# Linear attention, layer norms and a block-quantised gated feed-forward

A Trainium2 kernel in raw Bass, and a series of changes to it. Each change is traced through the code, then its result is given.

With D = 256, I = 704, T = 64 tiles and NP = 32 pairs, the kernel runs an attention phase, `first(p)`, over pairs of tiles and then a feed-forward phase, `step(t)`, over single tiles, the two overlapping at `MERGE`. Each engine has its own unrolled program; cross-engine dependencies are carried by named semaphores whose awaited counts are mostly computed from the step. During attention the feed-forward weights lie at the end of `resid`, viewed as `scratch`, and are quantised in 11 chunks of `CW` columns, transposed by the tensor engine and split into high and low F32R parts, while `q_features` fills `resid` from the front. The arena's words are shared by the two phases, and most buffers in it have two slots chosen by parity. Products through `split_product` use three matmuls over high and low parts accumulated in PSUM.

## The inputs

The reference program's inputs, by name, type and shape:

~~~text
L0_attn_x: float32 [8, 1024, 256]
L0_attn_Wq: float32 [256, 256]
L0_attn_bq: float32 [256]
L0_attn_Wk: float32 [256, 256]
L0_attn_bk: float32 [256]
L0_attn_Wv: float32 [256, 256]
L0_attn_bv: float32 [256]
L0_attn_Wo: float32 [256, 256]
L0_attn_bo: float32 [256]
L0_attn_gamma: float32 [256]
L0_attn_beta: float32 [256]
L0_ffn_w_gate: float32 [704, 256]
L0_ffn_w_up: float32 [704, 256]
L0_ffn_w_down: float32 [256, 704]
~~~

## The kernel

This version passes the check below. Parts that the changes do not touch are left out, as marked.

~~~python
from contextlib import ExitStack
import concourse.bass as bass
from concourse import mybir
F32 = mybir.dt.float32
F32R = mybir.dt.float32r
F16 = mybir.dt.float16
BF16 = mybir.dt.bfloat16
U16 = mybir.dt.uint16
ALU = mybir.AluOpType
ACT = mybir.ActivationFunctionType
AX = mybir.AxisListType
P = 128
BLK = 16
HD = 16
EPS_K = 1e-6
EPS_LN = 1e-5
SCALE_MIN = 1e-12
NUDGE = 1.0 + 2.0 ** -21
F16_ONE = 2.0 ** -14
ROUND_HALF = 256.0
ROUND_MASK = 0xFE00
def after(eng, sem, count):
    if count > 0:
        eng.wait_ge(sem, count)
def build(nc, x, Wq, bq, Wk, bk, Wv, bv, Wo, bo, gamma, beta, w_gate, w_up, w_down, out):
    B, S, D = x.shape
    I = w_gate.shape[0]
    KT = D // P
    TPB = S // P
    T = B * TPB
    NP = T // 2
    PPB = TPB // 2
    LAG = 4
    VW = D + I
    VB, VC = VW // BLK, 8
    XC = D // P
    HC = VC - XC
    G0, G1 = 512, I - 512
    RW, RN = 64, VW // 64
    XR = D // RW
# ... lines 41 to 43 left out
    x_plus = nc.dram_tensor("x_plus_scratch", (NP, P, 4 * D), F32, kind="Internal").ap()
    with ExitStack() as ctx:
        def sb(name, shape, dt=F32):
            return ctx.enter_context(nc.sbuf_tensor(name, shape, dt))
        def sem(name):
            return ctx.enter_context(nc.semaphore(name))
# ... lines 50 to 54 left out
        wkv_hi, wkv_lo = (sb(f"wkv_{n}", [P, KT, 2 * D], F32R) for n in ("hi", "lo"))
        wq_hi, wq_lo = (sb(f"wq_{n}", [P, KT, D], F32R) for n in ("hi", "lo"))
        wo_sb = sb("wo_sb", [P, KT, D])
        wgu_hi, wgu_lo = (sb(f"wgu_{n}", [P, KT, 2 * I], F32R) for n in ("hi", "lo"))
        wd_hi, wd_lo = (sb(f"wd_{n}", [P, HC, D], F32R) for n in ("hi", "lo"))
        headmask = sb("headmask", [P, P])
        rows_hi = sb("rows_hi", [2, D + P], F32R)
        rows = sb("rows", [P, D + P], F32R)
        gamma_b, beta_b, bo_b, bv_b = (sb(n, [P, D]) for n in ("gamma_b", "beta_b", "bo_b", "bv_b"))
        bq_c, bq_neg, bq_one = (sb(n, [P, KT]) for n in ("bq_c", "bq_neg", "bq_one"))
        mhalf, mone, eps_k = (sb(n, [P, 1]) for n in ("mhalf", "mone", "eps_k"))
        eps_v = sb("eps_v", [P, 3])
        xs = sb("xs", [P, 2, 2, 2, D])
        lnbuf = sb("lnbuf", [P, 7 * D])
        y1 = lnbuf[:, 0:2 * D].rearrange("p (s d) -> p s d", s=2)
        z1 = lnbuf[:, 2 * D:4 * D].rearrange("p (s d) -> p s d", s=2)
# ... lines 71 to 75 left out
        ARENA = 10200
        arena = sb("arena", [P, ARENA])
        at = [0]
        def take(words):
            at[0] += words
            assert at[0] <= ARENA, at[0]
            return arena[:, at[0] - words:at[0]]
# ... lines 83 to 86 left out
        kf = take(2 * 2 * D).rearrange("p (s n) -> p s n", s=2)
        khat = take(2 * 2 * D).rearrange("p (s n) -> p s n", s=2)
        kvt = take(KT * P).rearrange("p (m d) -> p m d", m=KT)
        qr = take(512)
        qe = take(2 * 512).rearrange("p (s n) -> p s n", s=2)
        ssq, se, seed = (take(64).rearrange("p (s n) -> p s n", s=2) for _ in range(3))
        klog, na, nb, ncb, knorm = (take(32) for _ in range(5))
        w_words = take(3 * 384)
        at[0] = 0
        am = take(2 * RN * 5).rearrange("p (s r c) -> p s r c", s=2, c=5)
        sn, s14, inv = (take(2 * VB).rearrange("p (s n) -> p s n", s=2) for _ in range(3))
        vy = take(2 * VW).rearrange("p (s n) -> p s n", s=2)
        vqb = take(RN * (RW + 2)).bitcast(U16).rearrange("p (s r c) -> p s r c", s=2, c=RW + 2)
        vqc = take(VW).rearrange("p (s n) -> p s n", s=2)
        va = take(2 * VC * P).rearrange("p (s n) -> p s n", s=2)
        gact = take(I)
        h = take(2 * I).rearrange("p (s n) -> p s n", s=2)
        r3 = take(2 * D).rearrange("p (s d) -> p s d", s=2)
        ob = take(2 * 2 * D).rearrange("p (s j d) -> p s j d", s=2, j=2)
        scratch = resid[:, :, :].rearrange("p t d -> p (t d)")
        NW = 2 * I * D // P + D * I // P
        end = T * D
        wraw = scratch[:, end - NW:end]
        CW = 384
        o = end - NW
        wqn = w_words[:, 0:CW].bitcast(F16).rearrange("p (s n) -> p s n", s=2)
        wy = w_words[:, CW:3 * CW].rearrange("p (s n) -> p s n", s=2)
        wkv_st = scratch[:, o - 1536:o - 512].rearrange("p (k n) -> p k n", k=KT)
        wq_st = scratch[:, o - 512:o].rearrange("p (k n) -> p k n", k=KT)
        NB = NW // BLK
        wam, wsn, ws14, winv = (lnbuf[:, i * NB:(i + 1) * NB] for i in range(4))
        rows_st = lnbuf[0:2, 4 * NB:4 * NB + D + P]
        def halves(y):
            return y.bitcast(BF16).rearrange("p (n two) -> p n two", two=2)[:, :, 1]
        def blocks(a):
            return a.rearrange("p (g e) -> p g e", e=BLK)
        def each(a):
            return a.unsqueeze(2).broadcast_to([P, a.shape[1], BLK])
        def lines(a):
            return a.rearrange("p (r c) -> p r c", c=RW)
        xT_hi, xT_lo = (a[:, :].rearrange("p (k n) -> p k n", k=KT) for a in (actT_hi, actT_lo))
        vT_hi, vT_lo = (a[:, :].rearrange("p (s c n) -> p s c n", s=2, c=VC) for a in (actT_hi, actT_lo))
        def f32(a):
            return a.bitcast(F32)
        ps = ctx.enter_context(nc.psum_tensor("banks", [P, 8, 512], F32))
        X_BANK, KV_ACC, KV_BANK, Q_BANK = 0, 1, 2, 6
        G_BANK, U_BANK, GU_BANK, T_BANK, AT_BANK, DN_BANK = 6, 7, 0, 4, 2, (3, 1)
        wk_in, wv_in, wq_in, wffn_in, consts_in, rows_in = (
            sem(n) for n in ("wk_in", "wv_in", "wq_in", "wffn_in", "consts_in", "rows_in"))
        consts_set, small_set, cols_set, mask_s = sem("consts_set"), sem("small_set"), sem("cols_set"), sem("mask")
        watt_hi, watt_lo = sem("watt_hi"), sem("watt_lo")
        rows_zero, rows_st_s, rows_hi_s, rows_lo_s, rows_s = sem("rows_zero"), sem("rows_whole"), sem("rows_hi"), sem("rows_lo"), sem("rows_done")
        w_amax, w_nudged, w_scale_s, w_scaled, w_f16, w_half, w_rounded, w_deq = (
            sem(n) for n in ("w_amax", "w_nudged", "w_scales", "w_scaled", "w_f16", "w_half", "w_rounded", "w_deq"))
        wT_ps, wT_hi, wT_lo = sem("wT_ps"), sem("wT_hi"), sem("wT_lo")
        x_in = [sem(f"x_in{i}") for i in range(PPB)]
        xT_ps, xT_hi_s, xT_lo_s = sem("xT_ps"), sem("xT_hi_done"), sem("xT_lo_done")
        kv_ps, k_exp, k_feat, v_s, k_sq, k_ssq, k_se, k_log, k_seed = (
            sem(n) for n in ("kv_ps", "k_exp", "k_feat", "v_done", "k_sq", "k_ssq", "k_se", "k_log", "k_seed"))
# ... lines 146 to 155 left out
        am_s, sn_s, scale_s, scaled, f16_s, half_s, round_s, deq_s, pad_s = (
            sem(n) for n in ("amax", "nudged", "scales", "scaled", "f16", "half", "rounded", "dequantised", "pad"))
        vT_ps, vT_hi_s, vT_lo_s = sem("vT_ps"), sem("vT_hi"), sem("vT_lo")
        gu_ps, g_act, h_s = sem("gu_ps"), sem("g_act"), sem("h_done")
        dn_ps, r3_s, ob_s = sem("dn_ps"), sem("r3_done"), sem("ob_done")
        stored = [sem(f"stored{i}") for i in range(2)]
        GU_TILES = 2 * I // P
        DW = KT * I
        NCH = NW // CW
        CH = [(c * CW, (c + 1) * CW) for c in range(NCH)]
        WG = []
        for n in range(KT):
            for k0, k1 in ((0, 4), (4, 6)):
                cols = [n * I + k * P for k in range(k0, k1)]
                WG.append((cols, wd_hi[:, k0:k1, n * P:(n + 1) * P], wd_lo[:, k0:k1, n * P:(n + 1) * P]))
        for i0, i1 in ((0, 4), (4, 8), (8, GU_TILES)):
            for k in range(KT):
                cols = [DW + i * D + k * P for i in range(i0, i1)]
                WG.append((cols, wgu_hi[:, k, i0 * P:i1 * P], wgu_lo[:, k, i0 * P:i1 * P]))
        PACE = 2
        WG_STEP = {}
        for g, (cols, _, _) in enumerate(WG):
            ready = PACE * ((max(cols) + P - 1) // CW) + 4
            WG_STEP[max([ready] + [step + 1 for step in WG_STEP])] = g
        def wg_view(g):
            cols, hi, _ = WG[g]
            v = ps[:, X_BANK, 0:len(cols) * P]
            return v if len(hi.shape) == 2 else v.rearrange("p (k n) -> p k n", n=P)
        def wg_chunks(g):
            return (max(WG[g][0]) + P - 1) // CW + 1
        def chunk_at(step):
            return step // PACE if step % PACE == 0 and 0 <= step // PACE < NCH else None
        def there(t):
            return 0 <= t < T
        def pair(p):
            return 0 <= p < NP
        def joint(n):
            return there(n) or there(n - LAG)
        def columns(n):
            return 0 if there(n) else D, VW if there(n - LAG) else D
        def chunks(n):
            return 0 if there(n) else XC, VC if there(n - LAG) else XC
        def bank_chunks(n):
            c0, c1 = chunks(n)
            return [(ps[:, T_BANK + a // 4, a % 4 * P:(a % 4 + b - a) * P].rearrange("p (k n) -> p k n", n=P), a, b)
                    for a, b in ((c0, min(c1, 4)), (4, c1)) if a < b]
        def kv_banks(p):
            return KV_BANK + 2 * (p % 2)
        def aggregated(t):
            return sum(min(max(c, 0), T) for c in (t + 9, t + 7, t - 4))
        def rooted(t):
            return t + 8
        FIRST, LAST = -9, T + 5
        MERGE = NP - 1
        TAIL = 5
# ... lines 211 to 213 left out
            def load_x(p):
                b, r = p // PPB, p % PPB
                sp.dma_start(xin[:, 2 * r:2 * r + 2, :],
                             x_rows[b * P:(b + 1) * P, 2 * r * D:(2 * r + 2) * D]).then_inc(x_in[r], 16)
# ... lines 218 to 254 left out
        def _(pe):
            def split_product(dst, stat, mov, n, begun=False, shared=False):
                for k in range(n):
                    (sh, sl), (mh, ml) = stat(k), mov(k)
                    nc.tensor.matmul(dst, sl, mh, start=(k == 0 and not begun), stop=False, skip_group_check=shared)
                    nc.tensor.matmul(dst, sh, ml, start=False, stop=False, skip_group_check=shared)
                    last = nc.tensor.matmul(dst, sh, mh, start=False, stop=(k == n - 1), skip_group_check=shared)
                return last
# ... lines 263 to 296 left out
            def q_project(u):
# ... lines 298 to 303 left out
                split_product(ps[:, Q_BANK + m, :],
                              lambda k: (wq_hi[:, k, m * P:(m + 1) * P], wq_lo[:, k, m * P:(m + 1) * P]),
                              lambda k: (xT_hi[:, k, c], xT_lo[:, k, c]), KT).then_inc(q_ps, 1)
            def kv_out(b):
                pe.wait_ge(kvt_s, b + 1)
                pe.wait_ge(q_feat, min(4 * b + 5, NP - 1))
                for m in range(KT):
                    last = nc.tensor.matmul(ps[:, Q_BANK, m * D:(m + 1) * D], kvt[:, m, :], wo_sb[:, m, :],
                                            start=True, stop=True)
                last.then_inc(mo_ps, 1)
            def weights_turn(g):
                pe.wait_ge(w_deq, wg_chunks(g))
                after(pe, wT_lo, g)
                for i, c in enumerate(WG[g][0]):
                    last = nc.tensor.transpose(ps[:, X_BANK, i * P:(i + 1) * P], wraw[:, c:c + P], ident[:, :])
                last.then_inc(wT_ps, 1)
            def first(p):
                if pair(p + 1):
                    if p - 1 in WG_STEP:
                        pe.wait_ge(wT_lo, WG_STEP[p - 1] + 1)
                    x_transpose(p + 1)
                if p == 0:
                    pe.wait_ge(watt_lo, 1)
                    pe.wait_ge(rows_s, 2)
                if pair(p):
                    kv_project(p)
# ... lines 330 to 351 left out
            def gate_up(t, part):
                s = t % 2
                if part < 2:
                    after(pe, h_s, 2 * t - 1)
                    c = slice(part * I, part * I + G0)
                    split_product(ps[:, (G_BANK, U_BANK)[part], :], lambda k: (vT_hi[:, s, k, :], vT_lo[:, s, k, :]),
                                  lambda k: (wgu_hi[:, k, c], wgu_lo[:, k, c]), KT).then_inc(gu_ps, 1)
                else:
                    after(pe, h_s, 2 * t)
                    tails = [w[:, :, :].rearrange("p k (w c) -> p k w c", w=2)[:, :, :, G0:I] for w in (wgu_hi, wgu_lo)]
                    split_product(ps[:, GU_BANK, 0:2 * G1].rearrange("p (w c) -> p w c", w=2),
                                  lambda k: (vT_hi[:, s, k, :], vT_lo[:, s, k, :]),
                                  lambda k: (tails[0][:, k, :, :], tails[1][:, k, :, :]), KT).then_inc(gu_ps, 1)
            def turn(n):
                c0, c1 = chunks(n)
                pe.wait_ge(deq_s, n + 1)
                after(pe, vT_lo_s, n)
                for c in range(c0, c1):
                    last = nc.tensor.transpose(ps[:, T_BANK + c // 4, (c % 4) * P:(c % 4 + 1) * P],
                                               va[:, n % 2, c * P:(c + 1) * P], ident[:, :])
                last.then_inc(vT_ps, 1)
            def down(t):
                s = (t + LAG) % 2
                after(pe, r3_s, t - 1)
                split_product(ps[:, DN_BANK[t % 2], 0:D],
                              lambda k: (vT_hi[:, s, XC + k, :], vT_lo[:, s, XC + k, :]),
                              lambda k: (wd_hi[:, k, :], wd_lo[:, k, :]), HC).then_inc(dn_ps, 1)
            def step(t):
                if joint(t):
                    pe.wait_ge(vT_lo_s, t + 1)
                if there(t):
                    gate_up(t, 0)
                    gate_up(t, 1)
                if joint(t + 1):
                    if t + 1 < 2:
                        pe.wait_ge(pad_s, 1)
                    turn(t + 1)
                if there(t):
                    gate_up(t, 2)
                if there(t + 9):
                    attend(t + 9)
                if there(t - LAG):
                    down(t - LAG)
# ... lines 395 to 403 left out
        def _(act):
            act.dma_start(rows_st[:, 0:D], bk.partition_broadcast(2)).then_inc(rows_in, 16)
            act.dma_start(bv_b[:, :], bv.partition_broadcast(P)).then_inc(consts_in, 16)
            act.dma_start(bq_c[:, :], bq.rearrange("(m p) -> p m", p=P), allow_slow_non_contiguous=True).then_inc(consts_in, 16)
# ... lines 408 to 412 left out
            def x_high(p):
                act.wait_ge(xT_ps, p + 1)
                c = slice((p % PPB) * 2 * P, (p % PPB + 1) * 2 * P)
                nc.scalar.activation(xT_hi[:, :, c], ps[:, X_BANK, :].rearrange("p (k n) -> p k n", k=KT),
                                     ACT.Copy).then_inc(xT_hi_s, 1)
            def w_f16_chunk(c):
                a, b = CH[c]
                act.wait_ge(w_scaled, c + 1)
                after(act, w_deq, c - 1)
                nc.scalar.activation(wqn[:, c % 2, :], halves(wy[:, c % 2, :]), ACT.Copy, scale=F16_ONE).then_inc(w_f16, 1)
            def weights_high(g):
                act.wait_ge(wT_ps, g + 1)
                nc.scalar.activation(WG[g][1], wg_view(g), ACT.Copy).then_inc(wT_hi, 1)
            def k_seeds(p):
                act.wait_ge(k_ssq, p + 1)
                after(act, k_norm, p - 1)
                nc.scalar.activation(klog, ssq[:, p % 2, :], ACT.Ln, bias=eps_k[:, :]).then_inc(k_log, 1)
                nc.scalar.activation(se[:, p % 2, :], ssq[:, p % 2, :], ACT.Identity, bias=eps_k[:, :]).then_inc(k_se, 1)
                act.wait_ge(k_log, p + 1)
                nc.scalar.activation(seed[:, p % 2, :], klog, ACT.Exp, scale=-0.5).then_inc(k_seed, 1)
            def q_maps(u):
                act.wait_ge(q_ps, u + 1)
                after(act, q_e, u)
                m = u % KT
                nc.scalar.activation(qr, ps[:, Q_BANK + m, :], ACT.Relu, bias=bq_neg[:, m:m + 1], scale=-1.0).then_inc(q_r, 1)
                act.wait_ge(q_r, u + 1)
                after(act, q_feat, u - 1)
                nc.scalar.activation(qe[:, u % 2, :], qr, ACT.Exp, scale=-1.0).then_inc(q_e, 1)
            def k_exps(p):
                act.wait_ge(kv_ps, p + 1)
                after(act, k_feat, p)
                b = kv_banks(p)
                nc.scalar.activation(kexp, ps[:, b:b + 2, 0:D], ACT.Exp, bias=mone[:, :]).then_inc(k_exp, 1)
            def k_squares(p):
                act.wait_ge(k_feat, p + 1)
                after(act, k_ssq, p)
                nc.scalar.activation(ksq, kf[:, p % 2, :], ACT.Square).then_inc(k_sq, 1)
            def kv_out_copy(b):
                act.wait_ge(mo_ps, b + 1)
                nc.scalar.activation(mo[:, b, :, :], ps[:, Q_BANK, :].rearrange("p (m d) -> p m d", m=KT),
                                     ACT.Copy).then_inc(mo_sb, 1)
            def first(p):
                if pair(p + 1):
                    x_high(p + 1)
                if p == -1:
                    act.wait_ge(rows_st_s, 1)
                    nc.scalar.activation(rows_hi[:, :], rows_st, ACT.Copy).then_inc(rows_hi_s, 1)
                    act.wait_ge(wk_in, 16)
                    act.wait_ge(wv_in, 16)
                    nc.scalar.activation(wkv_hi[:, :, :], wkv_st, ACT.Copy).then_inc(watt_hi, 1)
                    act.wait_ge(wq_in, 16)
                    nc.scalar.activation(wq_hi[:, :, :], wq_st, ACT.Copy).then_inc(watt_hi, 1)
                    act.wait_ge(cols_set, 2)
                    act.wait_ge(small_set, 4)
# ... lines 467 to 470 left out
                if pair(p - 2):
                    q_maps(p - 2)
                if pair(p):
                    k_exps(p)
                if p in WG_STEP:
                    weights_high(WG_STEP[p])
                if chunk_at(p - 2) is not None:
                    w_f16_chunk(chunk_at(p - 2))
                if pair(p):
                    k_squares(p)
            def to_f16(n):
                a, b = columns(n)
                act.wait_ge(scaled, n + 1)
                after(act, round_s, n - 1)
                nc.scalar.activation(vqb[:, n % 2, a // RW:b // RW, 0:RW].bitcast(F16), lines(halves(vy[:, n % 2, a:b])),
                                     ACT.Copy, scale=F16_ONE).then_inc(f16_s, 1)
            def add_half(n):
                a, b = columns(n)
                act.wait_ge(f16_s, n + 1)
                q = vqb[:, n % 2, a // RW:b // RW, 0:RW]
                nc.scalar.activation(q, q, ACT.Copy, bias=ROUND_HALF).then_inc(half_s, 1)
            def high(n):
                act.wait_ge(vT_ps, n + 1)
                parts = bank_chunks(n)
                for view, a, b in parts:
                    nc.scalar.activation(vT_hi[:, n % 2, a:b, :], view, ACT.Copy).then_inc(vT_hi_s, 3 - len(parts))
            def silu(t, part):
                act.wait_ge(gu_ps, 3 * t + (1, 3)[part])
                after(act, h_s, 2 * t + part - 1)
                if part == 0:
                    nc.scalar.activation(gact[:, 0:G0], ps[:, G_BANK, :], ACT.Silu).then_inc(g_act, 1)
                else:
                    nc.scalar.activation(gact[:, G0:I], ps[:, GU_BANK, 0:G1], ACT.Silu).then_inc(g_act, 1)
            def ln1_apply(u, t):
                act.wait_ge(root_s, rooted(t))
                after(act, w1_s, u - 1)
                nc.scalar.activation(z1[:, u % 2, :], y1[:, u % 2, :], ACT.Identity, scale=rstd[:, t % 2, 0:1],
                                     bias=nmr[:, t % 2, 0:1]).then_inc(z1_s, 1)
            def ln2_apply(u, t):
                act.wait_ge(root_s, rooted(t))
                nc.scalar.activation(resid[:, u, :], w1[:, u % 3, :], ACT.Identity, scale=rstd[:, t % 2, 1:2],
                                     bias=nmr[:, t % 2, 1:2]).then_inc(x1_s, 1)
            def ln3_apply(u, t):
                act.wait_ge(root_s, rooted(t))
                if u % 2 == 0:
                    after(act, stored[u // 2 % 2], u // 4 * 16)
                nc.scalar.activation(ob[:, u // 2 % 2, u % 2, :], r3[:, u % 2, :], ACT.Identity, scale=rstd[:, t % 2, 2:3],
                                     bias=nmr[:, t % 2, 2:3]).then_inc(ob_s, 1)
            def step(t):
                if there(t):
                    silu(t, 0)
                if there(t + 7):
                    ln1_apply(t + 7, t)
                if there(t + 5):
                    ln2_apply(t + 5, t)
                if there(t - 6):
                    ln3_apply(t - 6, t)
                if joint(t + 1):
                    high(t + 1)
                if there(t):
                    silu(t, 1)
                if joint(t + 3):
                    to_f16(t + 3)
                    add_half(t + 3)
# ... lines 535 to 542 left out
        @block.vector
        def _(dve):
            nc.vector.memset(mhalf[:, :], -0.5).then_inc(small_set, 1)
            nc.vector.memset(mone[:, :], -1.0).then_inc(small_set, 1)
            nc.vector.memset(eps_k[:, :], EPS_K).then_inc(small_set, 1)
            nc.vector.memset(rows_st[:, D:], 1.0).then_inc(small_set, 1)
            nc.vector.memset(f32(rows[:, :]), 0.0).then_inc(rows_zero, 1)
            nc.vector.memset(eps_v[:, :], EPS_LN).then_inc(mv_set, 1)
            nc.vector.memset(mv[:, :, :, :], 1.0).then_inc(mv_set, 1)
            dve.wait_ge(mv_set, 1)
            nc.vector.memset(eps_v[:, 0:1], EPS_K).then_inc(mv_set, 1)
            def x_low(p):
                dve.wait_ge(xT_hi_s, p + 1)
                c = slice((p % PPB) * 2 * P, (p % PPB + 1) * 2 * P)
                nc.vector.tensor_tensor(xT_lo[:, :, c], ps[:, X_BANK, :].rearrange("p (k n) -> p k n", k=KT),
                                        f32(xT_hi[:, :, c]), ALU.subtract).then_inc(xT_lo_s, 1)
            def scales_of(a, sn_, s14_, inv_, sem_sn, sem_sc, v):
                nc.vector.tensor_scalar(sn_, a, NUDGE / 6.0, SCALE_MIN * NUDGE, ALU.mult, ALU.max).then_inc(sem_sn, 1)
                nc.vector.tensor_scalar(s14_, a, 1.0 / 6.0 / F16_ONE, SCALE_MIN / F16_ONE, ALU.mult, ALU.max)
                dve.wait_ge(sem_sn, v)
                nc.vector.reciprocal(inv_, sn_).then_inc(sem_sc, 1)
            def w_scales(c):
                g = slice(CH[c][0] // BLK, CH[c][1] // BLK)
                dve.wait_ge(wffn_in, 5 * 16)
                nc.vector.tensor_reduce(wam[:, g], blocks(wraw[:, CH[c][0]:CH[c][1]]), AX.X, ALU.max,
                                        apply_absolute_value=True).then_inc(w_amax, 1)
                dve.wait_ge(w_amax, c + 1)
                scales_of(wam[:, g], wsn[:, g], ws14[:, g], winv[:, g], w_nudged, w_scale_s, c + 1)
            def w_round(c):
                dve.wait_ge(w_f16, c + 1)
                q = wqn[:, c % 2, :].bitcast(U16)
                nc.vector.tensor_scalar(q, q, ROUND_HALF, None, ALU.add).then_inc(w_half, 1)
                dve.wait_ge(w_half, c + 1)
                nc.vector.tensor_scalar(q, q, ROUND_MASK, None, ALU.bitwise_and).then_inc(w_rounded, 1)
            def weights_low(g):
                dve.wait_ge(wT_hi, g + 1)
                nc.vector.tensor_tensor(WG[g][2], wg_view(g), f32(WG[g][1]), ALU.subtract).then_inc(wT_lo, 1)
            def q_features(u):
                g, m = u // KT, u % KT
                dve.wait_ge(q_e, u + 1)
                nc.vector.scalar_tensor_tensor(out=resid[:, 4 * g:4 * g + 4, m * P:(m + 1) * P],
                                               in0=ps[:, Q_BANK + m, :].rearrange("p (j n) -> p j n", n=P),
                                               scalar=bq_one[:, m:m + 1],
                                               in1=qe[:, u % 2, :].rearrange("p (j n) -> p j n", n=P),
                                               op0=ALU.add, op1=ALU.max).then_inc(q_feat, 1)
            def k_features(p):
                dve.wait_ge(k_exp, p + 1)
                after(dve, k_hat, p - 1)
                b = kv_banks(p)
                nc.vector.scalar_tensor_tensor(out=kf[:, p % 2, :].rearrange("p (j c) -> p j c", j=2), in0=kexp, scalar=1.0,
                                               in1=ps[:, b:b + 2, 0:D], op0=ALU.min, op1=ALU.max).then_inc(k_feat, 1)
            def v_bias(p):
                after(dve, kv_acc, p - 2)
                b = kv_banks(p)
                nc.vector.tensor_tensor(vb[:, p % 3, :, :], ps[:, b:b + 2, D:2 * D],
                                        bv_b[:, :].unsqueeze(1).broadcast_to([P, 2, D]), ALU.add).then_inc(v_s, 1)
            def k_sums(p):
                dve.wait_ge(k_sq, p + 1)
                after(dve, k_seed, p - 1)
                after(dve, k_se, p - 1)
                nc.vector.tensor_reduce(ssq[:, p % 2, :], ksq.rearrange("p (g e) -> p g e", e=HD), AX.X,
                                        ALU.add).then_inc(k_ssq, 1)
            def mask_heads(b):
                dve.wait_ge(kv_acc, PPB * (b + 1))
                after(dve, mo_ps, b)
                nc.vector.tensor_tensor(kvt, ps[:, KV_ACC, 0:KT * P].rearrange("p (m d) -> p m d", m=KT),
                                        headmask[:, :].unsqueeze(1).broadcast_to([P, KT, P]), ALU.mult).then_inc(kvt_s, 1)
            def first(p):
                if pair(p + 1):
                    x_low(p + 1)
                if p == -1:
                    dve.wait_ge(rows_hi_s, 1)
                    dve.wait_ge(rows_zero, 1)
                    nc.vector.tensor_tensor(rows[0:2, 0:D], rows_st[:, 0:D], f32(rows_hi[:, 0:D]),
                                            ALU.subtract).then_inc(rows_lo_s, 1)
                    nc.vector.tensor_copy(rows[0:2, D:], f32(rows_hi[:, D:])).then_inc(rows_s, 1)
                    dve.wait_ge(rows_lo_s, 1)
                    nc.vector.tensor_copy(rows[0:1, 0:D], f32(rows_hi[0:1, 0:D])).then_inc(rows_s, 1)
                    for i, (lo, hi, stage) in enumerate(((wkv_lo, wkv_hi, wkv_st), (wq_lo, wq_hi, wq_st))):
                        dve.wait_ge(watt_hi, i + 1)
                        nc.vector.tensor_tensor(lo[:, :, :], stage, f32(hi[:, :, :]), ALU.subtract).then_inc(watt_lo, 1)
                    dve.wait_ge(consts_set, 4)
                if p >= 6 and (p - 6) % PPB == 0:
                    mask_heads((p - 6) // PPB)
                if pair(p - 2):
                    q_features(p - 2)
                if pair(p):
                    k_features(p)
                    v_bias(p)
                if p in WG_STEP:
                    weights_low(WG_STEP[p])
                if chunk_at(p) is not None:
                    w_scales(chunk_at(p))
                if chunk_at(p - 3) is not None:
                    w_round(chunk_at(p - 3))
                if pair(p):
                    k_sums(p)
            def amax_x(n):
                dve.wait_ge(x1_s, n + 1)
                after(dve, scale_s, n - 1)
                nc.vector.tensor_reduce(am[:, n % 2, 0:XR, 0:4], resid[:, n, :].rearrange("p (r c e) -> p r c e", c=4, e=BLK),
                                        AX.X, ALU.max, apply_absolute_value=True).then_inc(am_s, 1 if there(n - LAG) else 2)
            def amax_h(n):
                dve.wait_ge(h_s, 2 * (n - LAG) + 2)
                after(dve, scale_s, n - 1)
                nc.vector.tensor_reduce(am[:, n % 2, XR:RN, 0:4],
                                        h[:, n % 2, :].rearrange("p (r c e) -> p r c e", c=4, e=BLK),
                                        AX.X, ALU.max, apply_absolute_value=True).then_inc(am_s, 1 if there(n) else 2)
            def joint_scales(n):
                s = n % 2
# ... lines 653 to 658 left out
                nc.vector.tensor_scalar(four[0], am[:, s, r, 0:4], NUDGE / 6.0, SCALE_MIN * NUDGE, ALU.mult,
                                        ALU.max).then_inc(sn_s, 1)
                nc.vector.tensor_scalar(four[1], am[:, s, r, 0:4], 1.0 / 6.0 / F16_ONE, SCALE_MIN / F16_ONE, ALU.mult, ALU.max)
                dve.wait_ge(sn_s, n + 1)
                nc.vector.reciprocal(inv[:, s, g], sn[:, s, g]).then_inc(scale_s, 1)
            def cut(n):
                a, b = columns(n)
                dve.wait_ge(half_s, n + 1)
                after(dve, deq_s, n - 1)
                nc.vector.tensor_scalar(lines(vqc[:, n % 2, :].bitcast(U16)[:, a:b]), vqb[:, n % 2, a // RW:b // RW, 0:RW],
                                        ROUND_MASK, None, ALU.bitwise_and).then_inc(round_s, 1)
            def low(n):
                parts = bank_chunks(n)
                for i, (view, a, b) in enumerate(parts):
                    dve.wait_ge(vT_hi_s, 2 * n + 1 + i)
                    last = nc.vector.tensor_tensor(vT_lo[:, n % 2, a:b, :], view, f32(vT_hi[:, n % 2, a:b, :]), ALU.subtract)
                last.then_inc(vT_lo_s, 1)
# ... lines 676 to 685 left out
            def residual(u):
                dve.wait_ge(dn_ps, u + 1)
                after(dve, ob_s, u - 1)
                nc.vector.tensor_tensor(r3[:, u % 2, :], ps[:, DN_BANK[u % 2], 0:D], resid[:, u, :], ALU.add).then_inc(r3_s, 1)
            def ln1_sum(u):
                dve.wait_ge(o_ps, u + 1)
                dve.wait_ge(xs_in[u // 2 % 2], 16 * (u // 4 + 1))
                after(dve, z1_s, u - 1)
                nc.vector.tensor_tensor(y1[:, u % 2, :], ps[:, AT_BANK, 0:D], xs[:, u // 2 % 2, u % 2, 0, :],
                                        ALU.add).then_inc(y1_s, 1)
            def aggregate(i, t, count):
                dve.wait_ge(st_s, count)
                nc.vector.bn_aggr(mv[:, (t + 1) % 2, i, :], st[:, i, :]).then_inc(agg_s, 1)
            def step(t):
                n1, n2, n3 = there(t + 8), there(t + 6), there(t - 5)
                have = aggregated(t - 1)
                if n3:
                    residual(t - 5)
                if joint(t + 2):
                    cut(t + 2)
                if there(t + 4):
                    if t + 4 == 0:
                        dve.wait_ge(phase_a, 4)
                        nc.vector.memset(va[:, :, VW:VC * P], 0.0).then_inc(pad_s, 1)
                    amax_x(t + 4)
                if n1:
                    ln1_sum(t + 8)
                if n3:
                    dve.wait_ge(r3_s, t - 4)
                    nc.vector.bn_stats(st[:, 2, :], r3[:, (t - 5) % 2, :]).then_inc(st_s, 1)
                if n1:
                    dve.wait_ge(y1_s, t + 9)
                    nc.vector.bn_stats(st[:, 0, :], y1[:, (t + 8) % 2, :]).then_inc(st_s, 1)
                if there(t):
                    gated(t, 0)
                if n2:
                    dve.wait_ge(w1_s, t + 7)
                    nc.vector.bn_stats(st[:, 1, :], w1[:, (t + 6) % 3, :]).then_inc(st_s, 1)
                if n1 or n2 or n3:
                    after(dve, root_s, rooted(t - 1))
                if n3:
                    aggregate(2, t, have + 1)
                if n1:
                    aggregate(0, t, have + n3 + 1)
                if n2:
                    aggregate(1, t, have + n3 + n1 + 1)
                if joint(t + 1):
                    low(t + 1)
                if there(t):
                    gated(t, 1)
                    amax_h(t + 4)
                if joint(t + 4):
                    joint_scales(t + 4)
            dve.wait_ge(rows_in, 16)
            dve.wait_ge(small_set, 4)
            nc.vector.tensor_scalar(rows_st[:, 0:D], rows_st[:, 0:D], 1.0, None, ALU.add).then_inc(rows_st_s, 1)
            dve.wait_ge(consts_in, 6 * 16)
            nc.vector.tensor_scalar(bq_neg[:, :], bq_c[:, :], -1.0, None, ALU.mult).then_inc(cols_set, 1)
            nc.vector.tensor_scalar(bq_one[:, :], bq_c[:, :], 1.0, None, ALU.add).then_inc(cols_set, 1)
            for p in range(-1, MERGE + TAIL):
                first(p)
# ... lines 747 to 752 left out
        def _(pool):
            nc.gpsimd.memset(ident[:, :], 0.0).then_inc(consts_set, 1)
            pool.wait_ge(consts_set, 1)
            nc.gpsimd.affine_select(out=ident[:, :], in_=ident[:, :], compare_op=ALU.not_equal, fill=1.0, base=0,
                                    pattern=[[-1, P]], channel_multiplier=1).then_inc(consts_set, 1)
            pool.wait_ge(consts_set, 2)
            nc.gpsimd.memset(headmask[:, :], 1.0).then_inc(mask_s, 1)
            hm = headmask[:, :].rearrange("p (g e) -> p g e", e=HD)
            pool.wait_ge(mask_s, 1)
            nc.gpsimd.affine_select(out=hm, in_=hm, compare_op=ALU.is_ge, fill=0.0, base=0,
                                    pattern=[[-HD, P // HD], [0, HD]], channel_multiplier=1).then_inc(mask_s, 1)
            pool.wait_ge(mask_s, 2)
            nc.gpsimd.affine_select(out=hm, in_=hm, compare_op=ALU.is_ge, fill=0.0, base=HD - 1,
                                    pattern=[[HD, P // HD], [0, HD]], channel_multiplier=-1).then_inc(consts_set, 2)
            def w_scaled_chunk(c):
                a, b = CH[c]
                pool.wait_ge(w_scale_s, c + 1)
                after(pool, w_f16, c - 1)
                nc.gpsimd.tensor_tensor(blocks(wy[:, c % 2, :]), blocks(wraw[:, a:b]), each(winv[:, a // BLK:b // BLK]),
                                        ALU.mult).then_inc(w_scaled, 1)
            def w_deq_chunk(c):
                a, b = CH[c]
                pool.wait_ge(w_rounded, c + 1)
                pool.wait_ge(w_scaled, c + 1)
                nc.gpsimd.tensor_tensor(blocks(wraw[:, a:b]), blocks(wqn[:, c % 2, :]), each(ws14[:, a // BLK:b // BLK]),
                                        ALU.mult).then_inc(w_deq, 1)
            def k_newton(p):
                s = p % 2
                pool.wait_ge(k_seed, p + 1)
                pool.wait_ge(k_se, p + 1)
                nc.gpsimd.tensor_tensor(na, se[:, s, :], seed[:, s, :], ALU.mult).then_inc(nw_a, 1)
                pool.wait_ge(nw_a, p + 1)
                nc.gpsimd.tensor_tensor(nb, na, seed[:, s, :], ALU.mult).then_inc(nw_b, 1)
                pool.wait_ge(nw_b, p + 1)
                nc.gpsimd.tensor_scalar(ncb, nb, -0.5, 1.5, ALU.mult, ALU.add).then_inc(nw_c, 1)
                pool.wait_ge(nw_c, p + 1)
                after(pool, k_hat, p)
                nc.gpsimd.tensor_tensor(knorm, ncb, seed[:, s, :], ALU.mult).then_inc(k_norm, 1)
            def k_normalise(p):
                pool.wait_ge(k_norm, p + 1)
                pool.wait_ge(k_feat, p + 1)
                after(pool, kv_acc, p - 1)
                nc.gpsimd.tensor_tensor(blocks(khat[:, p % 2, :]), blocks(kf[:, p % 2, :]), each(knorm),
                                        ALU.mult).then_inc(k_hat, 1)
            def x_biases(p):
                r = p % PPB
                pool.wait_ge(x_in[r], 16 * (p // PPB + 1))
                after(pool, xs_out[p % 2], 16 * (p // 2))
                for kind, row in enumerate((bo_b, beta_b)):
                    nc.gpsimd.tensor_tensor(xs[:, p % 2, :, kind, :], xin[:, 2 * r:2 * r + 2, :],
                                            row[:, :].unsqueeze(1).broadcast_to([P, 2, D]), ALU.add).then_inc(xb_s, 1)
            def first(p):
                if pair(p - 1):
                    k_newton(p - 1)
                    k_normalise(p - 1)
                if p == 0:
                    pool.wait_ge(consts_in, 6 * 16)
                if pair(p):
                    x_biases(p)
                if chunk_at(p - 1) is not None:
                    w_scaled_chunk(chunk_at(p - 1))
                if chunk_at(p - 3) is not None:
                    w_deq_chunk(chunk_at(p - 3))
            def roots(t):
                s = t % 2
                pool.wait_ge(agg_s, aggregated(t - 1))
                after(pool, z1_s, min(t + 6, T))
                after(pool, x1_s, min(t + 4, T))
                after(pool, ob_s, t - 7)
                after(pool, root_s, rooted(t - 1))
                nc.gpsimd.tensor_tensor(ve[:, :], mv[:, s, :, 1], eps_v[:, :], ALU.add).then_inc(ve_s, 1)
                nc.gpsimd.tensor_tensor(nm[:, :], mv[:, s, :, 0], mone[:, :].broadcast_to([P, 3]), ALU.mult).then_inc(nm_s, 1)
                pool.wait_ge(ve_s, rooted(t))
                nc.gpsimd.tensor_tensor(rstd[:, s, :], ve[:, :], mhalf[:, :].broadcast_to([P, 3]), ALU.pow).then_inc(pow_s, 1)
                pool.wait_ge(pow_s, rooted(t))
                pool.wait_ge(nm_s, rooted(t))
                nc.gpsimd.tensor_tensor(nmr[:, s, :], nm[:, :], rstd[:, s, :], ALU.mult).then_inc(root_s, 1)
            def over_scales(n):
                s = n % 2
# ... lines 832 to 840 left out
            def ln1_affine(u):
                pool.wait_ge(z1_s, u + 1)
                nc.gpsimd.tensor_tensor(z1[:, u % 2, :], z1[:, u % 2, :], gamma_b[:, :], ALU.mult).then_inc(zg_s, 1)
                pool.wait_ge(zg_s, u + 1)
                pool.wait_ge(xs_in[u // 2 % 2], 16 * (u // 4 + 1))
# ... lines 846 to 848 left out
            def dequantise(n):
                a, b = columns(n)
                pool.wait_ge(round_s, n + 1)
                after(pool, vT_ps, n - 1)
                nc.gpsimd.tensor_tensor(blocks(va[:, n % 2, a:b]), blocks(vqc[:, n % 2, :].bitcast(F16)[:, a:b]),
                                        each(s14[:, n % 2, a // BLK:b // BLK]), ALU.mult).then_inc(deq_s, 1)
            def step(t):
                if t > FIRST + 1:
                    roots(t)
                if joint(t + 3):
                    over_scales(t + 3)
                if there(t + 7):
                    ln1_affine(t + 7)
                if joint(t + 2):
                    dequantise(t + 2)
            for p in range(-1, MERGE + TAIL):
                first(p)
                if p >= MERGE:
                    step(FIRST + p - MERGE)
            nc.gpsimd.drain().then_inc(phase_a, 1)
            for t in range(FIRST + TAIL, LAST + 2):
                step(t)
_INS = ["L0_attn_x", "L0_attn_Wq", "L0_attn_bq", "L0_attn_Wk", "L0_attn_bk", "L0_attn_Wv", "L0_attn_bv", "L0_attn_Wo",
        "L0_attn_bo", "L0_attn_gamma", "L0_attn_beta", "L0_ffn_w_gate", "L0_ffn_w_up", "L0_ffn_w_down"]
def kernel(**inputs):
# ... lines 874 to 879 left out
    for name in _INS:
        a = _np.ascontiguousarray(inputs[name])
        arrays[f"in_{name}_dram"] = a
        args.append(nc.dram_tensor(f"in_{name}_dram", a.shape, _mybir.dt.from_np(a.dtype), kind="ExternalInput").ap())
    shape = inputs["L0_attn_x"].shape
    args.append(nc.dram_tensor("out_dram", shape, _mybir.dt.float32, kind="ExternalOutput").ap())
# ... lines 886 to 889 left out
~~~

## The check

Each version is built for the chip and then run in the instruction-level simulator with its race detector on. The run must end, and the outputs must be finite and agree with the reference within bounds. A version can fail by a data race (a PSUM bank conflict among them), a semaphore race, a deadlock, NaN or inf, wrong values, a read of memory that it has not written, or a refusal by the build. The simulator fills memory that was never written with NaN and refuses most reads of bytes that still belong to an earlier tile.

## Change 1, to the kernel above

~~~diff
--- before.py
+++ after.py
@@ -91,7 +91,6 @@
         qe = take(2 * 512).rearrange("p (s n) -> p s n", s=2)
         ssq, se, seed = (take(64).rearrange("p (s n) -> p s n", s=2) for _ in range(3))
         klog, na, nb, ncb, knorm = (take(32) for _ in range(5))
-        w_words = take(3 * 384)
         at[0] = 0
         am = take(2 * RN * 5).rearrange("p (s r c) -> p s r c", s=2, c=5)
         sn, s14, inv = (take(2 * VB).rearrange("p (s n) -> p s n", s=2) for _ in range(3))
@@ -107,10 +106,9 @@
         NW = 2 * I * D // P + D * I // P
         end = T * D
         wraw = scratch[:, end - NW:end]
-        CW = 384
-        o = end - NW
-        wqn = w_words[:, 0:CW].bitcast(F16).rearrange("p (s n) -> p s n", s=2)
-        wy = w_words[:, CW:3 * CW].rearrange("p (s n) -> p s n", s=2)
+        wqn = scratch[:, end - NW - NW // 2:end - NW].bitcast(F16)
+        o = end - NW - NW // 2 - NW
+        wy = scratch[:, o:o + NW]
         wkv_st = scratch[:, o - 1536:o - 512].rearrange("p (k n) -> p k n", k=KT)
         wq_st = scratch[:, o - 512:o].rearrange("p (k n) -> p k n", k=KT)
         NB = NW // BLK
@@ -161,6 +159,7 @@
         stored = [sem(f"stored{i}") for i in range(2)]
         GU_TILES = 2 * I // P
         DW = KT * I
+        CW = 384
         NCH = NW // CW
         CH = [(c * CW, (c + 1) * CW) for c in range(NCH)]
         WG = []
@@ -172,19 +171,13 @@
             for k in range(KT):
                 cols = [DW + i * D + k * P for i in range(i0, i1)]
                 WG.append((cols, wgu_hi[:, k, i0 * P:i1 * P], wgu_lo[:, k, i0 * P:i1 * P]))
-        PACE = 2
-        WG_STEP = {}
-        for g, (cols, _, _) in enumerate(WG):
-            ready = PACE * ((max(cols) + P - 1) // CW) + 4
-            WG_STEP[max([ready] + [step + 1 for step in WG_STEP])] = g
+        WG_STEP = {5 + g if g < 4 else 6 + g: g for g in range(len(WG))}
         def wg_view(g):
             cols, hi, _ = WG[g]
             v = ps[:, X_BANK, 0:len(cols) * P]
             return v if len(hi.shape) == 2 else v.rearrange("p (k n) -> p k n", n=P)
         def wg_chunks(g):
             return (max(WG[g][0]) + P - 1) // CW + 1
-        def chunk_at(step):
-            return step // PACE if step % PACE == 0 and 0 <= step // PACE < NCH else None
         def there(t):
             return 0 <= t < T
         def pair(p):
@@ -373,9 +366,10 @@
             def down(t):
                 s = (t + LAG) % 2
                 after(pe, r3_s, t - 1)
+                size = [min(P, I - k * P) for k in range(HC)]
                 split_product(ps[:, DN_BANK[t % 2], 0:D],
-                              lambda k: (vT_hi[:, s, XC + k, :], vT_lo[:, s, XC + k, :]),
-                              lambda k: (wd_hi[:, k, :], wd_lo[:, k, :]), HC).then_inc(dn_ps, 1)
+                              lambda k: (vT_hi[0:size[k], s, XC + k, :], vT_lo[0:size[k], s, XC + k, :]),
+                              lambda k: (wd_hi[0:size[k], k, :], wd_lo[0:size[k], k, :]), HC).then_inc(dn_ps, 1)
             def step(t):
                 if joint(t):
                     pe.wait_ge(vT_lo_s, t + 1)
@@ -418,8 +412,7 @@
             def w_f16_chunk(c):
                 a, b = CH[c]
                 act.wait_ge(w_scaled, c + 1)
-                after(act, w_deq, c - 1)
-                nc.scalar.activation(wqn[:, c % 2, :], halves(wy[:, c % 2, :]), ACT.Copy, scale=F16_ONE).then_inc(w_f16, 1)
+                nc.scalar.activation(wqn[:, a:b], halves(wy[:, a:b]), ACT.Copy, scale=F16_ONE).then_inc(w_f16, 1)
             def weights_high(g):
                 act.wait_ge(wT_ps, g + 1)
                 nc.scalar.activation(WG[g][1], wg_view(g), ACT.Copy).then_inc(wT_hi, 1)
@@ -474,8 +467,8 @@
                     k_exps(p)
                 if p in WG_STEP:
                     weights_high(WG_STEP[p])
-                if chunk_at(p - 2) is not None:
-                    w_f16_chunk(chunk_at(p - 2))
+                if 0 <= p - 2 < NCH:
+                    w_f16_chunk(p - 2)
                 if pair(p):
                     k_squares(p)
             def to_f16(n):
@@ -570,7 +563,7 @@
                 scales_of(wam[:, g], wsn[:, g], ws14[:, g], winv[:, g], w_nudged, w_scale_s, c + 1)
             def w_round(c):
                 dve.wait_ge(w_f16, c + 1)
-                q = wqn[:, c % 2, :].bitcast(U16)
+                q = wqn[:, CH[c][0]:CH[c][1]].bitcast(U16)
                 nc.vector.tensor_scalar(q, q, ROUND_HALF, None, ALU.add).then_inc(w_half, 1)
                 dve.wait_ge(w_half, c + 1)
                 nc.vector.tensor_scalar(q, q, ROUND_MASK, None, ALU.bitwise_and).then_inc(w_rounded, 1)
@@ -631,10 +624,10 @@
                     v_bias(p)
                 if p in WG_STEP:
                     weights_low(WG_STEP[p])
-                if chunk_at(p) is not None:
-                    w_scales(chunk_at(p))
-                if chunk_at(p - 3) is not None:
-                    w_round(chunk_at(p - 3))
+                if 0 <= p < NCH:
+                    w_scales(p)
+                if 0 <= p - 3 < NCH:
+                    w_round(p - 3)
                 if pair(p):
                     k_sums(p)
             def amax_x(n):
@@ -767,14 +760,13 @@
             def w_scaled_chunk(c):
                 a, b = CH[c]
                 pool.wait_ge(w_scale_s, c + 1)
-                after(pool, w_f16, c - 1)
-                nc.gpsimd.tensor_tensor(blocks(wy[:, c % 2, :]), blocks(wraw[:, a:b]), each(winv[:, a // BLK:b // BLK]),
+                nc.gpsimd.tensor_tensor(blocks(wy[:, a:b]), blocks(wraw[:, a:b]), each(winv[:, a // BLK:b // BLK]),
                                         ALU.mult).then_inc(w_scaled, 1)
             def w_deq_chunk(c):
                 a, b = CH[c]
                 pool.wait_ge(w_rounded, c + 1)
                 pool.wait_ge(w_scaled, c + 1)
-                nc.gpsimd.tensor_tensor(blocks(wraw[:, a:b]), blocks(wqn[:, c % 2, :]), each(ws14[:, a // BLK:b // BLK]),
+                nc.gpsimd.tensor_tensor(blocks(wraw[:, a:b]), blocks(wqn[:, a:b]), each(ws14[:, a // BLK:b // BLK]),
                                         ALU.mult).then_inc(w_deq, 1)
             def k_newton(p):
                 s = p % 2
@@ -809,10 +801,10 @@
                     pool.wait_ge(consts_in, 6 * 16)
                 if pair(p):
                     x_biases(p)
-                if chunk_at(p - 1) is not None:
-                    w_scaled_chunk(chunk_at(p - 1))
-                if chunk_at(p - 3) is not None:
-                    w_deq_chunk(chunk_at(p - 3))
+                if 0 <= p - 1 < NCH:
+                    w_scaled_chunk(p - 1)
+                if 0 <= p - 3 < NCH:
+                    w_deq_chunk(p - 3)
             def roots(t):
                 s = t % 2
                 pool.wait_ge(agg_s, aggregated(t - 1))
~~~

It moves `wqn` and `wy` from two-slot arena buffers to full-length regions of `scratch`, processes one weight chunk per step under a fixed `WG_STEP`, and trims `down`'s last contraction to `I`. Two things are to be checked: whether `q_features` writes no `resid` tile before its `wy`, `wqn` or `wraw` words are consumed, and whether every `w_deq` count awaited in `weights_turn` is reachable at its step.

At step p `q_features(p - 2)` writes half p % 2, 128 words, of each of tiles 4g to 4g + 3, with g = (p - 2) // 2. `NW` is 4224 words, so in 256-word tiles `wy` spans 22.75 to 39.25, `wqn` runs on to 47.5 and `wraw` to 64. Group 5 meets `wy` chunk 0 at step 12; group 6 enters tile 24 at step 14. `w_round(p - 3)` has made the vector engine await `w_f16` 9 before step 12 and 11 before step 14, so those chunks are read. `wqn` is met at step 20 and `wraw`, which starts in the second half of tile 47, at step 25. `weights_low(9)`, at step 15, awaits `wT_hi` 10, which follows the last transposes and `w_deq` 11.

`WG_STEP` uses steps 5 to 8 and 10 to 15. The `wg_chunks` counts are 2, 2, 4, 4, 6, 7, 9, 9, 11, 11. Before those steps `w_round` has been issued for 2, 3, 4, 5, 7, 8, 9, 10, 11, 11 chunks. Every awaited `w_deq` therefore rests on rounding from earlier steps.

Each chunk owns its words, so the dropped slot waits have nothing left to guard, and `size` gives both `down` operands 64 partitions in the last chunk.

Verdict: it passes the check.

Result: the version passed the check.

## Change 2, on top of change 1

~~~diff
--- before.py
+++ after.py
@@ -59,7 +59,7 @@
         wd_hi, wd_lo = (sb(f"wd_{n}", [P, HC, D], F32R) for n in ("hi", "lo"))
         headmask = sb("headmask", [P, P])
         rows_hi = sb("rows_hi", [2, D + P], F32R)
-        rows = sb("rows", [P, D + P], F32R)
+        rows = sb("rows", [2, D + P], F32R)
         gamma_b, beta_b, bo_b, bv_b = (sb(n, [P, D]) for n in ("gamma_b", "beta_b", "bo_b", "bv_b"))
         bq_c, bq_neg, bq_one = (sb(n, [P, KT]) for n in ("bq_c", "bq_neg", "bq_one"))
         mhalf, mone, eps_k = (sb(n, [P, 1]) for n in ("mhalf", "mone", "eps_k"))
@@ -366,10 +366,9 @@
             def down(t):
                 s = (t + LAG) % 2
                 after(pe, r3_s, t - 1)
-                size = [min(P, I - k * P) for k in range(HC)]
                 split_product(ps[:, DN_BANK[t % 2], 0:D],
-                              lambda k: (vT_hi[0:size[k], s, XC + k, :], vT_lo[0:size[k], s, XC + k, :]),
-                              lambda k: (wd_hi[0:size[k], k, :], wd_lo[0:size[k], k, :]), HC).then_inc(dn_ps, 1)
+                              lambda k: (vT_hi[:, s, XC + k, :], vT_lo[:, s, XC + k, :]),
+                              lambda k: (wd_hi[:, k, :], wd_lo[:, k, :]), HC).then_inc(dn_ps, 1)
             def step(t):
                 if joint(t):
                     pe.wait_ge(vT_lo_s, t + 1)
~~~

It declares `rows` with two partitions, keeping its memset, and lets `down` contract over all 128 partitions of every chunk. Two things are to be checked: whether the partitions of the last `vT_hi`, `vT_lo`, `wd_hi` and `wd_lo` chunk beyond `I` hold finite values whose products are zero, and whether every matmul reading `rows` agrees with its two-partition shape.

Chunk k = 5 of `down` has I - 640 = 64 real rows, leaving partitions 64 to 127 beyond `I`. For `vT_hi` and `vT_lo` these come from `va` columns 960 to 1023, which the memset that signals `pad_s` zeroes in both slots. `dequantise` stops at column `VW`, 960, and `turn` runs its first tiles behind `pe.wait_ge(pad_s, 1)`. `high` therefore copies zeros and `low` subtracts zero from zero.

For `wd_hi` and `wd_lo`, groups 1 and 3 transpose whole 128-column blocks from `wraw` columns 640 and 1344, ending at 767 and 1471. The surplus columns belong to the next weight block. `wg_chunks` returns 2 and 4 for them, which covers columns 0 to 767 and 0 to 1535, so the surplus is dequantised and finite. Finite times zero adds nothing.

`rows` carries the bias plus one in `0:D` and ones in `D:`, so both factors of its product shrink together to two partitions. The memset now covers those two and gives the single `rows_zero` count awaited. The later writes address `rows[0:2, ...]` and `rows[0:1, ...]`, inside the tile.

Verdict: it passes the check.

Result: the version passed the check.

## Change 3, on top of change 2

~~~diff
--- before.py
+++ after.py
@@ -59,7 +59,7 @@
         wd_hi, wd_lo = (sb(f"wd_{n}", [P, HC, D], F32R) for n in ("hi", "lo"))
         headmask = sb("headmask", [P, P])
         rows_hi = sb("rows_hi", [2, D + P], F32R)
-        rows = sb("rows", [2, D + P], F32R)
+        rows = sb("rows", [P, D + P], F32R)
         gamma_b, beta_b, bo_b, bv_b = (sb(n, [P, D]) for n in ("gamma_b", "beta_b", "bo_b", "bv_b"))
         bq_c, bq_neg, bq_one = (sb(n, [P, KT]) for n in ("bq_c", "bq_neg", "bq_one"))
         mhalf, mone, eps_k = (sb(n, [P, 1]) for n in ("mhalf", "mone", "eps_k"))
@@ -623,6 +623,8 @@
                     v_bias(p)
                 if p in WG_STEP:
                     weights_low(WG_STEP[p])
+                if pair(p):
+                    k_sums(p)
                 if 0 <= p < NCH:
                     w_scales(p)
                 if 0 <= p - 3 < NCH:
~~~

It declares `rows` with `P` partitions again and adds a `k_sums(p)` call between `weights_low` and `w_scales` in the vector engine's `first`. Two things are to be checked: whether `k_ssq` advances by exactly the one count per pair that `k_seeds` and `k_squares` assume, and whether `k_sums` writes no `ssq` slot while `k_seeds` may be reading it.

`k_sums` ends in `.then_inc(k_ssq, 1)`. The vector engine's `first(p)` now calls it before `w_scales` and again after `w_round`, so `k_ssq` rises by 2 per pair. `k_seeds(p)` awaits p + 1 and `k_squares(p)` awaits p. Their one-to-one counting is gone: after pair 0 the count is 2, which already satisfies `k_seeds(1)`.

At p = 0 the first call writes `ssq[:, 0, :]` and raises `k_ssq` to 1. That releases `k_seeds(0)` on ScalarE, whose `ACT.Ln` and `ACT.Identity` both read `ssq[:, 0, :]`. The second call writes the same slot. Its `dve.wait_ge(k_sq, 1)` is already met, and both `after` calls carry count -1, for which `after` emits no wait. Between the two calls `w_scales(0)` awaits only `wffn_in`, `w_amax` and `w_nudged`, none of them signalled by a ScalarE activation.

The second write is thus unordered with the `ACT.Identity` read, a data race on `ssq`. The early release of `k_seeds(1)` is a second fault, but it needs the very increment that this second write produces, so the slot race comes first.

Verdict: it fails with a data race.

Result: the version failed with a data race.

~~~text
RaceCondition: Single-core race (core 0)
WRITE(arena) without proper synchronization with prior op READ(arena) which is Activation instruction #17, but this WRITE is only synchronized with Activation instructions through #14.
Prior Instruction I-5247 : ACT Activation out=[dt.float32@arena_set+8512:[[10200, 128], [1, 32]]] in=[dt.float32@arena_set+8448:[[10200, 128], [1, 32]], dt.float32@eps_k_set:[[1, 128], [1, 1]], 1, 0] func=ActivationFunctionType.Identity  update:S[k_se]++1
Current Instruction I-7369 : DVE TensorReduce wait:S[k_sq]>=1 out=[dt.float32@arena_set+8448:[[10200, 128], [1, 32]]] in=[dt.float32@arena_set+4096:[[10200, 128], [16, 32], [1, 16]]] op=AluOpType.add axis=AxisListType.X  update:S[k_ssq]++1
~~~
